# A change to a kernel

A Trainium2 kernel in raw Bass. Each change is traced through the code before it is run; then its result is given, and at the end why.

## The inputs

From the reference program:

~~~python
kernel_name = 'mk_perceiver_d2_seqx_r4_6875f8'
~~~

The reference program's inputs, by name, type and shape:

~~~text
x: float32 [2, 256, 256]
ctx_1024: float32 [2, 4096, 256]
L0_xattn_Wq: float32 [256, 512]
L0_xattn_Wk: float32 [256, 512]
L0_xattn_Wv: float32 [256, 512]
L0_xattn_Wo: float32 [512, 256]
L0_xattn_bo: float32 [256]
L0_attn_wq: float32 [256, 256]
L0_attn_wk: float32 [256, 256]
L0_attn_wv: float32 [256, 256]
L0_attn_wgq: float32 [256, 128]
L0_attn_wgk: float32 [256, 128]
L0_attn_wgv: float32 [256, 128]
L0_attn_r_out_w: float32 [128, 256]
L0_attn_gate_local_w: float32 [16, 16]
L0_attn_gate_remote_w: float32 [16, 16]
L0_attn_w_out: float32 [256, 256]
L0_ffn_gate_w: float32 [256, 8]
L0_ffn_w1: float32 [8, 256, 1024]
L0_ffn_b1: float32 [8, 1024]
L0_ffn_w2: float32 [8, 1024, 256]
L0_ffn_b2: float32 [8, 256]
L1_xattn_wq: float32 [256, 256]
L1_xattn_bq: float32 [256]
L1_xattn_wk: float32 [256, 256]
L1_xattn_bk: float32 [256]
L1_xattn_wv: float32 [256, 256]
L1_xattn_bv: float32 [256]
L1_xattn_wo: float32 [256, 256]
L1_xattn_bo: float32 [256]
L1_attn_w: float32 [256]
L1_attn_u: float32 [256]
L1_attn_mix_k: float32 [256]
L1_attn_mix_v: float32 [256]
L1_attn_mix_r: float32 [256]
L1_attn_Wk: float32 [256, 256]
L1_attn_Wv: float32 [256, 256]
L1_attn_Wr: float32 [256, 256]
L1_attn_Wo: float32 [256, 256]
L1_ffn_Wr: float32 [8, 256]
L1_ffn_W1: float32 [8, 256, 1024]
L1_ffn_W2: float32 [8, 1024, 256]
~~~

## The kernel

This version passes the check below. Parts that the changes do not touch are left out, as marked.

~~~python
import numpy as np
import concourse.bass as bass
from concourse import mybir
from contextlib import ExitStack
F32 = mybir.dt.float32
BF16 = mybir.dt.bfloat16
F32R = mybir.dt.float32r
U32 = mybir.dt.uint32
ALU = mybir.AluOpType
ACT = mybir.ActivationFunctionType
AX = mybir.AxisListType
B, S, D = 2, 256, 256
# ... lines 13 to 15 left out
CHUNK = 512
NCH = CTX // CHUNK
KT = CHUNK // 128
# ... lines 19 to 22 left out
UNITS = 4
CHUNKS = UNITS * NCH
LAG = NCH + 1
STEPS = CHUNKS + LAG
HPU0, HPU1 = 4, 8
TURNED = CHUNKS // 2
VRING = 10
ERING = LAG + 1
# ... lines 31 to 36 left out
def is_turned(g):
    return 0 <= g < CHUNKS and g // NCH % 2 == 0
def turned_up_to(g):
    return sum(is_turned(n) for n in range(g + 1))
def perceiver(nc, ins, out):
    ctx = ExitStack()
    with ctx:
# ... lines 44 to 63 left out
        def at(name, start, shape, dt=F32):
            return nc.alloc_sbuf_tensor_at(name, [128, *shape], dt, offset=base + 4 * start)
        arena = at("arena", 0, [20480])[:]
        q_hi, q_hh, q_lm = (at(f"q_{part}", 20480 + 4096 * n, [16, S], F32R) for n, part in enumerate(("hi", "hh", "lm")))
        c_hi, c_lo = (at(f"c_{part}", 32768 + 1024 * n, [2, CHUNK], F32R) for n, part in enumerate(("hi", "lo")))
        w_split = at("w_split", 34816, [4, 1024], F32R)
        wk_hi, wk_lo, wv_hi, wv_lo = (w_split[:, n, :].rearrange("p (f n) -> p f n", f=2) for n in range(4))
# ... lines 71 to 74 left out
        xn, xnT = P[:, 0, :].rearrange("p (t d) -> p t d", t=TT), P[:, 1, :].rearrange("p (f t) -> p f t", f=2)
        k0 = at("k0", 0, [LAG, HPU0, CHUNK], F32R)
        v0 = at("v0", 18432, [LAG, KT, 256])
        w0 = at("w0", 27648, [HPU0, CHUNK], F32R)
# ... lines 79 to 84 stand in the diff
        raw0 = at("raw0", 15360, [3, 2, 512])
        oT0 = qT
        wout0 = at("wout0", 34816, [4, D])
        c1 = [(at("c_hi1", 38912, [2, CHUNK], F32R), at("c_lo1", 43008, [2, CHUNK], F32R)), (c_hi, c_lo)]
        ef1 = at("ef1", 0, [ERING, 2, CHUNK], F32R)
        v1 = at("v1", 10240, [VRING, KT, 16, 17])
        st1 = at("st1", 21120, [4, CHUNK], F32R)
# ... lines 92 to 104 left out
        split_ctx = nc.dram_tensor("split_ctx", (B, NCH, 2, 128, 2 * CHUNK), F32).ap()
        bank = [ctx.enter_context(nc.psum_tensor(f"bank{i}", [128, 512], F32)) for i in (0, 1)]
        score = [ctx.enter_context(nc.psum_tensor(f"score{i}", [128, 1024], F32)) for i in range(2)]
# ... lines 108 to 115 left out
        set0 = phase("set0", "wk wv wq w0 whl qp q wo op res bias")
# ... lines 117 to 122 left out
            def n(self, key, count):
                return count + self.base[key]
# ... lines 125 to 133 left out
        CROSS = "ctx tr ch cl cw cr0 cr1 kp kh kl vp v ms red m mt mr md qh qs ql s p av st0 st1 st2 st3 acc accd d dc rd o ob"
        total0 = dict(ctx=16 * TURNED, tr=2 * TURNED, ch=2 * TURNED, cl=2 * TURNED, cw=32 * TURNED, cr0=16 * TURNED, cr1=16 * TURNED, kp=2 * CHUNKS, kh=2 * CHUNKS, kl=2 * CHUNKS,
                      vp=2 * CHUNKS, v=2 * CHUNKS, ms=8 * CHUNKS, red=8 * CHUNKS, m=UNITS, mt=UNITS, mr=UNITS, md=16 * UNITS,
                      qh=8 * UNITS, qs=0, ql=4 * UNITS, s=4 * CHUNKS, p=4 * CHUNKS, av=2 * CHUNKS, acc=6 * CHUNKS - 4, accd=2 * CHUNKS + 4,
                      st0=16 * CHUNKS, st1=16 * CHUNKS, st2=16 * CHUNKS, st3=16 * CHUNKS, d=UNITS, dc=UNITS - 1, rd=UNITS + 1, o=UNITS + 1, ob=UNITS)
        cross_sems = phase("x", CROSS)
        a0 = Phase(cross_sems, {k: 0 for k in total0})
        a1 = Phase(cross_sems, total0)
# ... lines 142 to 151 stand in the diff
        def query_bank1(j):
            return score[0][:, 0:S] if j == 0 else mix[:, 0:S]
        def query_bank(j):
            return score[1][:, 512 * j:512 * j + S] if j < 2 else mix[:, 0:S]
        def values1(u, i):
# ... lines 157 to 162 stand in the diff
            if t // NCH % 2 == 0:
                return [(), (0, 1), (), (2, 3, 4, 5), (), (), (), ()], (4, 6), 3
            return [(), (0, 1), (), (2, 3), (4, 5), (), (), ()], (5, 7), 4
        def done0(t, use):
            kind, n = use[0], int(use[1:] or 0)
            if kind == "d":
                return ("dc", (t - LAG) // NCH) if t > LAG and (t - LAG) % NCH == 0 else None
            if kind == "m":
                return ("red", 8 * (t - 1) + n + 1) if LAG <= t <= CHUNKS else None
            if kind == "t":
                return ("cl", 2 * half_index(t + 1) + n + 1) if is_turned(t + 1) else None
            return ({"k": "kl", "v": "v"}[kind], 2 * t + n + 1) if 0 <= t < CHUNKS else None
        def done1(t, use):
            kind, n = use[0], int(use[1:])
            if kind == "m":
                return ("red", 16 * (t - 1) + n + 1) if LAG <= t <= CHUNKS else None
            if not 0 <= t < CHUNKS:
                return None
            if kind == "v":
# ... lines 182 to 190 stand in the diff
            return 0 if t >= LAG else {"k0": 0, "v0": 1, "v1": 2}[use]
        def bank_of(a, t, use):
            return ring[place_of(a, t, use)]
        def freed(a, t, use):
            place, done = place_of(a, t, use), done0 if a is a0 else done1
            earlier = uses_of(a, t)[:uses_of(a, t).index(use)]
# ... lines 197 to 255 left out
        cm = once("cm", dict(a0="sp", a1="sp", b0="sp", b1="sp", h="pe", g="act", y="pe", yc="dve"), "lp t ex c xh xl pa pw pm pmc tr trc s res iota wr")
# ... lines 257 to 288 left out
        rw_y, rw_x = (at(f"rw_{k}", 3072 * n, [3, 2, B, S]) for n, k in enumerate("yx"))
        rw_e, rw_d, rw_Bc, rw_sr, rw_bv, rw_A, rw_A2, rw_B2, rw_num, rw_den, rw_out = (
            at(f"rw_{k}", 6144 + 1024 * n, [2, B, S]) for n, k in enumerate("e d Bc sr bv A A2 B2 num den out".split()))
        rw_o, rw_p, rw_q = (at(f"rw_{k}", 17408 + 1032 * n, [2, B, S + 1]) for n, k in enumerate("o p q".split()))
# ... lines 293 to 309 left out
        before = P[:, 3, 0:128]
        @program.sync
        def _(sp):
# ... lines 313 to 316 left out
            def cross0():
                a = a0
# ... lines 319 to 321 left out
                        sp.wait_ge(a["tr"], a.n("tr", 2 * half_index(g)))
                    sp.dma_start(c_in[:], chunks[half_index(g)]).then_inc(a["ctx"], 16)
                def store_split(g):
# ... lines 325 to 337 stand in the diff
                        sp.wait_ge(a["kl"], a.n("kl", 2 * g + 2))
                    if g:
                        sp.wait_ge(a["s"], a.n("s", 4 * (g - 1) + h + 1))
                    sp.dma_start(w0[0:64, h, :].bitcast(F32), k0[rows, g % LAG, h, :].bitcast(F32)).then_inc(a[f"st{h}"], 16)
                context(0)
                for n, w in ((1, "Wk"), (0, "Wq"), (2, "Wv")):
                    sp.dma_start(raw0[:, n, :, :], ins[f"L0_xattn_{w}"].rearrange("(f p) n -> p f n", p=128)).then_inc(set0[w.lower()], 16)
                sp.dma_start(row[0:1, 0:D], ins["L0_xattn_bo"].rearrange("(a n) -> a n", a=1)).then_inc(set0["bias"], 16)
                context(1)
# ... lines 347 to 352 stand in the diff
                    if is_turned(t + 2):
# ... lines 354 to 360 stand in the diff
                        sp.dma_start(wout0[:], ins["L0_xattn_Wo"].rearrange("(k p) n -> p k n", p=128)).then_inc(set0["wo"], 16)
                        attention_weights()
            def load_split1(g):
                a, (u, i) = a1, divmod(g, NCH)
                if g >= 2:
                    before_u, before_i = divmod(g - 2, NCH)
                    if before_u % 2 == 0:
                        sp.wait_ge(a["vp"], a.n("vp", values1(before_u, before_i) + 2))
                    else:
                        sp.wait_ge(a["kp"], a.n("kp", g - 1))
                for part in range(2):
                    sp.dma_start(c1[g % 2][part][:].rearrange("p f n -> p (f n)").bitcast(F32), split_ctx[u // 2, i, part]).then_inc(a[f"cr{g % 2}"], 16)
            def weights1():
                for n, w in enumerate(("w", "u", "mix_k", "mix_v", "mix_r")):
                    for f in range(2):
                        sp.dma_start(rw_vec[:, n, f:f + 1], ins[f"L1_attn_{w}"][128 * f:128 * f + 128].rearrange("(p a) -> p a", a=1)).then_inc(rw["w"], 16)
                for n, w in enumerate(("wq", "wk", "wv")):
                    sp.dma_start(nat1[:, n, :, :], ins[f"L1_xattn_{w}"].rearrange("(o p) n -> p o n", p=128)).then_inc(set1["w"], 16)
                sp.dma_start(wo_nat[:], ins["L1_xattn_wo"].rearrange("(o p) n -> p o n", p=128)).then_inc(set1["w"], 16)
                sp.wait_ge(a0["cw"], a0.n("cw", 32 * TURNED))
                load_split1(0)
                sp.dma_start(row[0:1, 0:D], ins["L1_xattn_bo"].rearrange("(a n) -> a n", a=1)).then_inc(set1["bias"], 16)
                for n, w in enumerate(("bq", "bk")):
# ... lines 384 to 392 left out
            def cross1():
                stage_free(3)
                for g in range(1, CHUNKS):
                    load_split1(g)
                    if g == LAG:
                        sp.wait_ge(set1["wop"], 2)
                        for n, w in enumerate(("Wk", "Wv", "Wr", "Wo")):
                            sp.dma_start(rw_nat[:, n], ins[f"L1_attn_{w}"].rearrange("(o p) n -> p o n", p=128)).then_inc(rw["w"], 16)
            def attention_weights():
                for n, w in enumerate(("wq", "wk", "wv")):
                    sp.dma_start(la_wqkv[:, n], ins[f"L0_attn_{w}"].rearrange("(f p) n -> p f n", p=128)).then_inc(la["w"], 16)
                for n, w in enumerate(("wgq", "wgk", "wgv")):
# ... lines 405 to 410 left out
                for n, w in enumerate(("gate_local_w", "gate_remote_w")):
# ... lines 412 to 462 left out
        def _(pool):
# ... lines 464 to 517 left out
            def cross1():
# ... lines 519 to 521 left out
                pool.memset(v1[:, :, :, :, 16:17], 1.0).then_inc(set1["ones"], 1)
                pool.wait_ge(set1["ones"], 1)
                def queries(u):
                    if u >= 2:
                        pool.wait_ge(a["s"], a.n("s", 8 * NCH * (u - 1)))
                    for k in range(4):
                        pool.wait_ge(a["qh"], a.n("qh", 8 * u + 2 * k + 2))
                        for block in (0, 2):
                            if u or k or block:
                                pool.wait_ge(a["qs"], a.n("qs", 8 * u + 2 * k + block // 2))
                            pool.tensor_copy(qs1[32 * block:32 * block + 32, u % 2, 2 * k:2 * k + 2, :],
                                             masked_queries1(u)[32 * k:32 * k + 32, 2 * k:2 * k + 2, :].bitcast(F32)).then_inc(a["qs"], 1)
                    pool.wait_ge(a["qs"], a.n("qs", 8 * u + 8))
                def stage_keys(g, k):
# ... lines 536 to 540 left out
                    for block, part in ((0, 0), (1, 0), (2, 1)):
                        pool.tensor_copy(st1[32 * block:32 * block + 32, k, :], ef1[rows, g % ERING, part, :].bitcast(F32)).then_inc(a[f"st{k}"], 16)
# ... lines 543 to 551 left out
                queries(0)
                high_queries(1)
                for g in range(CHUNKS):
                    if g % NCH == 2 and g // NCH + 1 < UNITS:
                        queries(g // NCH + 1)
# ... lines 557 to 614 left out
        def _(act):
# ... lines 616 to 624 left out
            def turned(n):
                ln = LN[n]
                act.wait_ge(ln["tr"], ln.n("tr", 1))
                act.activation(xnT[:, 0, :], bank[0][:], ACT.Copy).then_inc(ln["xT"], 1)
            def layer_norm(n):
                deviation(n)
                turned(n)
            def context_high(g, f):
                a = a0
# ... lines 634 to 640 stand in the diff
                for f in range(2):
                    context_high(0, f)
                act.wait_ge(set0["wk"], 16)
                act.activation(wk_hi, raw0[:, 1, :, :], ACT.Copy).then_inc(set0["w0"], 1)
                turned(0)
                act.wait_ge(set0["wv"], 16)
                act.activation(wv_hi, raw0[:, 2, :, :], ACT.Copy).then_inc(set0["w0"], 1)
            def cross0():
                a = a0
                def weights_of(u):
                    return unit_of(u)[1]
                def scaled_queries(j):
                    b, n = divmod(j, 4)
                    act.wait_ge(set0["qp"], j + 1)
                    act.activation(qT[:, n, S * b:S * b + S], query_bank(j), ACT.Copy, scale=64 ** -0.5).then_inc(set0["q"], 1)
                def queries(u, h):
                    b, half = unit_of(u)
                    rows = slice(64 * (h % 2), 64 * (h % 2) + 64)
                    act.wait_ge(set0["q"], min(2 * u + 2, 8))
                    if u == 3 and h == 0:
                        act.wait_ge(a["s"], a.n("s", 4 * NCH))
                    for dst in (slice(0, 64), slice(64, 128)):
                        act.activation(qh0[dst, u % 3, h, :], qT[rows, 2 * half + h // 2, S * b:S * b + S], ACT.Copy).then_inc(a["qh"], 1)
# ... lines 664 to 672 left out
                def keys(g, n):
                    src = bank_of(a, g, f"k{n}")
                    act.wait_ge(a["kp"], a.n("kp", 2 * g + n + 1))
                    act.activation(k0[0:64, g % LAG, 2 * n, :], src[0:64], ACT.Copy)
                    act.activation(k0[64:128, g % LAG, 2 * n + 1, :], src[64:128], ACT.Copy).then_inc(a["kh"], 1)
                def values(g, n):
                    act.wait_ge(a["vp"], a.n("vp", 2 * g + n + 1))
                    act.activation(v0[:, g % LAG, 2 * n:2 * n + 2, :].rearrange("p k d -> p (k d)"), bank_of(a, g, f"v{n}")[:],
                                   ACT.Copy).then_inc(a["v"], 1)
                def shift_row(u):
                    if u:
                        act.wait_ge(a["md"], a.n("md", 16 * u))
                    act.wait_ge(a["mt"], a.n("mt", u + 1))
                    act.activation(shift[0:8, :], score[1][0:8, 0:128], ACT.Copy).then_inc(a["mr"], 1)
                    act.wait_ge(a["mr"], a.n("mr", u + 1))
                    act.dma_start(ql0[64:65, u % 2, :, :].rearrange("a h q -> a (h q)").bitcast(F32), shift[0:8, :].bitcast(F32)).then_inc(a["md"], 16)
                def mixed(u):
                    b, half = unit_of(u)
                    act.wait_ge(a["av"], a.n("av", 2 * NCH * (u + 1)))
                    act.activation(oT0[:, 2 * half:2 * half + 2, S * b:S * b + S], mix[:].rearrange("p (n q) -> p n q", n=2),
                                   ACT.Copy).then_inc(a["ob"], 1)
                def sums(u):
                    act.wait_ge(a["d"], a.n("d", u + 1))
                    if u:
                        act.wait_ge(a["o"], a.n("o", u))
# ... lines 698 to 709 stand in the diff
                        for h in range(HPU0):
                            weights(g, h)
                    if t < CHUNKS:
                        for n in range(2):
                            keys(t, n)
                    if 1 <= t <= 6:
                        scaled_queries(t + 1)
                    if t % NCH == 0 and 0 < t <= CHUNKS:
# ... lines 718 to 729 stand in the diff
                act.activation(shift[0:1, 0:1], ones[0:1, 0:1], ACT.Sqrt)
                for n in range(3):
                    act.wait_ge(set1["wT"], n + 1)
                    pt = score[n // 2][:, 512 * (n % 2):512 * (n % 2) + 512]
                    if n == 2:
                        act.activation(wqT1[:], pt.rearrange("p (f n) -> p f n", f=2), ACT.Copy).then_inc(set1["wTc"], 1)
                    else:
                        hi = (wk_hi, wv_hi)[n]
                        act.activation(hi[:, :, 0:256], pt.rearrange("p (f n) -> p f n", f=2), ACT.Copy).then_inc(set1["w0"], 1)
            def cross1():
# ... lines 740 to 747 left out
                def keys(g):
                    half = unit_of(g // NCH)[1]
                    act.wait_ge(a["kp"], a.n("kp", g + 1))
                    act.activation(ef1[:, g % ERING, 0, :], bank_of(a, g, "k0")[:], ACT.Identity, bias=bias[:, 2 + half:3 + half]).then_inc(a["kh"], 1)
                def values(u, i, n):
                    count = values1(u, i) + n + 1
                    act.wait_ge(a["vp"], a.n("vp", count))
                    act.activation(v1[:, (NCH * (u // 2) + i) % VRING, 2 * n:2 * n + 2, :, 0:16],
                                   bank_of(a, NCH * u + i, f"v{n}")[:].rearrange("p (k h d) -> p k h d", k=2, h=16), ACT.Copy).then_inc(a["v"], 1)
                def shift_row(u):
                    if u:
                        act.wait_ge(a["md"], a.n("md", 16 * u))
                    act.wait_ge(a["mt"], a.n("mt", u + 1))
                    act.activation(shift[0:16, :], score[1][0:16, 0:128], ACT.Copy).then_inc(a["mr"], 1)
                    act.wait_ge(a["mr"], a.n("mr", u + 1))
                    act.dma_start(qs1[96:97, u % 2, :, :].rearrange("a h q -> a (h q)").bitcast(F32), shift[0:16, :].bitcast(F32)).then_inc(a["md"], 16)
                def mixed(u):
                    b, half = unit_of(u)
                    act.wait_ge(a["av"], a.n("av", 8 * NCH * (u + 1)))
                    act.activation(oT1[:, 2 * half:2 * half + 2, S * b:S * b + S], mix[:].rearrange("p (n q) -> p n q", n=2),
                                   ACT.Copy).then_inc(a["ob"], 1)
                def sums(u):
# ... lines 770 to 772 left out
                    act.activation(den1[:], score[1][:, 0:512].rearrange("p (n q) -> p n q", n=2), ACT.Copy).then_inc(a["dc"], 1)
                for t in range(STEPS):
                    g = t - LAG
                    u, i = divmod(t, NCH)
                    if g < 0:
                        keys(t)
                        if u % 2 == 0:
                            values(u, i, 0)
                            values(u, i, 1)
                        if t in (4, 5):
                            act.wait_ge(set1["wop"], t - 3)
                            act.activation(wout1[:, 2 * (t - 4):2 * (t - 4) + 2, :], mix[:].rearrange("p (k n) -> p k n", k=2), ACT.Copy).then_inc(set1["wTc"], 1)
                        if t == NCH:
                            shift_row(0)
# ... lines 787 to 792 left out
                    for n in range(8):
                        weights(g, n)
                        if t < CHUNKS:
                            if n == slots_of(t)[2] and (i or u % 2 == 0):
                                keys(t)
                            if i and n in (5, 7) and u % 2 == 0:
                                values(u, i, n // 2 - 2)
                    if i == 0:
                        if t <= CHUNKS:
                            shift_row(u - 1)
# ... lines 803 to 806 left out
                        if t < CHUNKS and u % 2 == 0:
                            values(u, i, 0)
                            values(u, i, 1)
            def local_attention():
                act.wait_ge(la["pd"], 1)
                for f in range(2):
                    act.wait_ge(la["pj"], 2 * f + 1)
                    act.activation(la_QT[:, f, :], score[f][:, 0:TOK], ACT.Copy).then_inc(la["pa"], 1)
                    act.wait_ge(la["pj"], 2 * f + 2)
                    act.activation(la_KT[:, f, WIN:], score[f][:, TOK:2 * TOK], ACT.Copy).then_inc(la["pa"], 1)
                    act.wait_ge(la["pa"], 3 * f + 1)
                    act.activation(la_Qm[:, 4 * f, :, 0, :], la_QT[:, f, :].rearrange("p (n q) -> p n q", q=WIN), ACT.Copy, scale=la_maskq[:, 0:1]).then_inc(la["pa"], 1)
                act.wait_ge(la["pj"], 5)
                act.activation(la_GQT[:], bank[2][:], ACT.Copy).then_inc(la["pa"], 1)
                act.wait_ge(la["gp"], 1)
                act.activation(la_gate[:], bank[3][:, 384:512].rearrange("p (n w a) -> p n w a", w=2, a=PAIRS), ACT.Sigmoid).then_inc(la["ga"], 1)
                for n in range(2):
                    act.wait_ge(la["pv"], 3 + n)
                    act.activation(la_V[:, 4 + 2 * n:6 + 2 * n, :, 0:HD], bank[2 + n][:].rearrange("p (w h d) -> p w h d", w=2, d=HD), ACT.Copy).then_inc(la["pa"], 1)
                def exponentials(n):
# ... lines 827 to 830 left out
                    for k in range(PAIRS):
                        part = la_S[:, n % 3, 128 * k:128 * k + 128]
                        last = act.activation(part, part, ACT.Exp, bias=la_m[:, n % 3, k:k + 1])
                    last.then_inc(la["e"], 1)
                def turned_context(n):
# ... lines 836 to 839 left out
                    act.activation(la_cT[:, blk // 2 % 2, :, WIN * (blk % 2):WIN * (blk % 2) + WIN],
                                   bank[1][:, 128 * (blk % 2):128 * (blk % 2) + 128].rearrange("p (r q) -> p r q", r=2), ACT.Copy).then_inc(la["ctc"], 1)
                exponentials(0)
                for n in range(len(LA_UNITS)):
# ... lines 844 to 847 left out
                    for k in range(2):
                        act.wait_ge(la["tr"], 2 * n + k + 1)
                        act.activation(la_PT[:, n % 2, 512 * k:512 * k + 512], bank[2 + k][:], ACT.Copy).then_inc(la["pt"], 1)
# ... lines 851 to 853 left out
            def dense_mixture():
                def high_w1(e):
                    act.wait_ge(em["w"], em.n("w", 16 * e + 16))
                    act.wait_ge(em["h"], em.n("h", FM * e))
                    act.activation(w1_hi, w1raw, ACT.Copy).then_inc(em["w1h"], 1)
                def expert(e, last=False):
                    for m in range(FM):
# ... lines 861 to 863 left out
                        if m == 1:
                            act.wait_ge(em["w2"], em.n("w2", 16 * e + 16))
                            act.wait_ge(em["y"], em.n("y", TT * e))
                            act.activation(w2_hi, w2raw, ACT.Copy).then_inc(em["w2h"], 1)
# ... lines 868 to 878 left out
            def rwkv():
# ... lines 880 to 883 left out
                for n in range(3):
                    for f in range(2):
                        act.activation(rw_y[:, n, f, :, 1:S], xt[:, f, :, 0:S - 1], ACT.Copy, scale=rw_rest[:, n, f:f + 1]).then_inc(rw["y"], 1)
# ... lines 887 to 898 left out
            def chunk_mixture():
                act.wait_ge(LN[5]["xn"], LN[5].n("xn", TT))
                act.activation(xn_hi, xn, ACT.Copy).then_inc(cm["xh"], 1)
                act.wait_ge(cm["t"], cm.n("t", 1))
                act.activation(tw[:, 1, :], tw[:, 0, :], ACT.Exp).then_inc(cm["ex"], 1)
                for n in range(4):
                    act.wait_ge(cm["pm"], cm.n("pm", n + 1))
                    act.activation(permT[:, n // 2, 512 * (n % 2):512 * (n % 2) + 512], score[n // 2][:, 512 * (n % 2):512 * (n % 2) + 512],
                                   ACT.Copy).then_inc(cm["pmc"], 1)
# ... lines 908 to 943 left out
        def _(pe):
# ... lines 945 to 952 left out
            def turn(g, f):
                a = a0
                if f == 0:
                    pe.wait_ge(a["ctx"], a.n("ctx", 16 * half_index(g) + 16))
                dst = place_free(a, g - 1, f"t{f}")
                for k in range(KT):
                    last = nc.tensor.transpose(dst[:, 128 * k:128 * k + 128], c_in[:, k, 128 * f:128 * f + 128], ident[:])
                last.then_inc(a["tr"], 1)
            def place_free(a, t, use):
                before_it = freed(a, t, use)
                if before_it:
                    pe.wait_ge(a[before_it[0]], a.n(*before_it))
                return bank_of(a, t, use)
            def three(dst, pairs):
                for n, (l, r) in enumerate(pairs):
                    last = mm(dst, l, r, start=(n == 0), stop=(n == len(pairs) - 1))
                return last
            def project(dst, cols_of_k, hi, lo, wk):
                (k_hi, k_lo), cols = wk, cols_of_k
                return three(dst, [(w[:, f, cols], v[:, f, :]) for f in range(2) for w, v in ((k_hi, hi), (k_hi, lo), (k_lo, hi))])
            def project_values(dst, k, hi, lo, cols):
                keys = slice(128 * k, 128 * k + 128)
                return three(dst, [(v[:, f, keys], w[:, f, cols]) for f in range(2) for v, w in ((hi, wv_hi), (hi, wv_lo), (lo, wv_hi))])
# ... lines 976 to 981 stand in the diff
                a = a0
                def scores(g, h):
                    u, i = divmod(g, NCH)
# ... lines 985 to 992 left out
                    for k in range(KT):
                        o, keys = score[h % 2][:, S * k:S * k + S], slice(128 * k, 128 * k + 128)
                        mm(o, k0[:, g % LAG, h, keys], qh0[:, u % 3, h, :], start=True, stop=False)
                        last = mm(o, w0[0:65, h, keys], ql0[0:65, u % 2, h, :], start=False, stop=True)
                    last.then_inc(a["s"], 1)
                def maxima(g, h):
# ... lines 999 to 1003 left out
                    early = g + 1 < LAG
                    if early and 4 * g + h >= 2:
                        pe.wait_ge(a["red"], a.n("red", 8 * g + 2 * h - 2))
                    for q in range(2):
                        dst = score[h % 2][:, 512 * q:512 * q + 512] if early else place_free(a, g + 1, f"m{2 * h + q}")[:]
                        mm(dst, qh0[:, u % 3, h, 128 * q:128 * q + 128], k0[:, g % LAG, h, :], start=True, stop=True).then_inc(a["ms"], 1)
                def mixture(g, n):
                    u, i = divmod(g, NCH)
                    if i == 0 and n == 0:
                        if u == 0:
                            pe.wait_ge(set0["q"], 8)
# ... lines 1015 to 1018 left out
                    for k in range(KT):
                        for j in range(2):
                            h = 2 * n + j
                            last = mm(mix[64 * j:64 * j + 64, S * n:S * n + S], v0[:, g % LAG, k, 64 * h:64 * h + 64],
                                      P[:, h, S * k:S * k + S], start=False, stop=False, skip_group_check=True, tile_position=(0, 64 * j))
                    last.then_inc(a["av"], 1)
                def keys(g, n):
                    half = unit_of(g // NCH)[1]
                    if n == 0 and is_turned(g):
                        pe.wait_ge(a["cl"], a.n("cl", 2 * half_index(g) + 2))
                    elif n == 0:
# ... lines 1030 to 1041 stand in the diff
                    if u:
                        pe.wait_ge(a["p"], a.n("p", 4 * NCH * u))
                    nc.tensor.transpose(score[1][0:8, 0:128], mneg[:, 0:8], ident[:]).then_inc(a["mt"], 1)
                def sums(u):
# ... lines 1046 to 1048 left out
                    dst = place_free(a, NCH * (u + 1) + LAG, "d")
                    for h in range(HPU0):
                        n, j = divmod(h, 2)
                        for k in range(2):
                            last = mm(dst[64 * j:64 * j + 64, S * n:S * n + S], ones[:, 0:64], sum0[:, h, S * k:S * k + S],
                                      start=(k == 0), stop=(k == 1), tile_position=(0, 64 * j))
                    last.then_inc(a["d"], 1)
                def queries(j):
                    b, n = divmod(j, 4)
                    if j > 2:
                        pe.wait_ge(set0["q"], j)
                    for f in range(2):
                        last = mm(query_bank(j), raw0[:, 0, f, 128 * n:128 * n + 128], xnT[:, f, S * b:S * b + S], start=(f == 0), stop=(f == 1))
                    last.then_inc(set0["qp"], 1)
                pe.wait_ge(set0["whl"], 1)
                for t in range(STEPS):
                    g = t - LAG
                    if t == 1:
                        pe.wait_ge(set0["q"], 2)
                    if g > 0 and g % NCH == 0:
                        sums(g // NCH - 1)
                    for h in range(HPU0):
                        if g >= 0:
                            scores(g, h)
                        if 1 <= t <= CHUNKS:
                            maxima(t - 1, h)
# ... lines 1075 to 1082 stand in the diff
                            keys(t, 1)
                        if t % NCH == 0 and t <= CHUNKS:
                            shift_row(t // NCH - 1)
                        mixture(g, 0)
                        mixture(g, 1)
                    if t == 0:
                        pe.wait_ge(set0["wq"], 16)
                        pe.wait_ge(LN[0]["xT"], LN[0].n("xT", 2))
# ... lines 1091 to 1103 stand in the diff
                pe.wait_ge(set0["bias"], 16)
                output(set0, a, oT0, wout0, sums)
            def output(setup, a, oT, wout, sums):
                def bias_row(n):
# ... lines 1108 to 1141 left out
            def cross1():
                a = a1
                def queries(j):
                    b, n = divmod(j, 2)
                    if j >= 2:
                        pe.wait_ge(set1["q"], j)
                    for f in range(2):
                        last = mm(query_bank1(j), wqT1[:, f, 128 * n:128 * n + 128], xnT[:, f, S * b:S * b + S], start=(f == 0), stop=(f == 1))
                    last.then_inc(set1["qp"], 1)
                def output_weights(j):
# ... lines 1152 to 1156 left out
                    for k in (2 * j, 2 * j + 1):
                        for o in range(2):
                            last = nc.tensor.transpose(mix[:, 256 * (k % 2) + 128 * o:256 * (k % 2) + 128 * o + 128],
# ... lines 1160 to 1178 left out
                def maxima(g, h):
# ... lines 1180 to 1184 left out
                    early = g + 1 < LAG
                    if early and 8 * g + h >= 2:
                        pe.wait_ge(a["red"], a.n("red", 16 * g + 2 * h - 2))
                    for q in range(2):
                        dst = score[h % 2][:, 512 * q:512 * q + 512] if early else place_free(a, g + 1, f"m{2 * h + q}")[:]
                        mm(dst, masked_queries1(u)[:, h, 128 * q:128 * q + 128], ef1[:, g % ERING, 0, :], start=True, stop=True).then_inc(a["ms"], 1)
# ... lines 1191 to 1208 left out
                def keys(g, products=range(6)):
                    half, (hi, lo) = unit_of(g // NCH)[1], c1[g % 2]
                    cols = slice(128 * half, 128 * half + 128)
                    for k in products:
                        f, (w, c) = k // 3, ((wk_hi, hi), (wk_hi, lo), (wk_lo, hi))[k % 3]
                        if k == 0:
                            pe.wait_ge(a[f"cr{g % 2}"], a.n(f"cr{g % 2}", 32 * (g // 2) + 32))
                            place_free(a, g, "k0")
                        last = mm(bank_of(a, g, "k0")[:], w[:, f, cols], c[:, f, :], start=(k == 0), stop=(k == 5))
                        if k == 5:
                            last.then_inc(a["kp"], 1)
                def values(g, n):
                    dst = place_free(a, g, f"v{n}")
                    for k in (2 * n, 2 * n + 1):
                        last = project_values(dst[:, 256 * (k % 2):256 * (k % 2) + 256], k, *c1[g % 2], slice(0, 256))
                    last.then_inc(a["vp"], 1)
                def shift_row(u):
                    pe.wait_ge(a["m"], a.n("m", u + 1))
                    if u:
                        pe.wait_ge(a["p"], a.n("p", 8 * NCH * u))
                    nc.tensor.transpose(score[1][0:16, 0:128], mneg[:, 0:16], ident[:]).then_inc(a["mt"], 1)
# ... lines 1230 to 1306 left out
            def local_attention():
                pe.wait_ge(la["w"], 432)
                pe.wait_ge(LN[1]["xT"], LN[1].n("xT", 2))
                def project(dst, pairs):
                    for k, (l, r) in enumerate(pairs):
                        last = mm(dst, l, r, start=(k == 0), stop=(k == len(pairs) - 1))
                    return last
                def values(n):
                    if n == 2:
                        pe.wait_ge(la["ga"], 1)
                    for k in range(2):
                        w = 2 * n + k
                        if w:
                            last = project(bank[n][:, 256 * k:256 * k + 256],
                                           [(xnT[:, f, WIN * (w - 1):WIN * (w + 1)], la_wqkv[:, 2, f, :]) for f in range(2)])
                        else:
                            for r in range(2):
                                for f in range(2):
                                    mm(bank[0][64 * r:64 * r + 64, 0:256], xnT[:, f, 0:WIN], la_wqkv[:, 2, f, :], start=(f == 0), stop=(f == 1), tile_position=(0, 64 * r))
                    last.then_inc(la["pv"], 1)
# ... lines 1327 to 1335 left out
                def scores(n):
                    kind, k = LA_UNITS[n]
                    dst = score[n % 2]
# ... lines 1339 to 1349 left out
                def turn(n):
                    pe.wait_ge(la["e"], n + 1)
                    for k in range(2):
                        if n:
                            pe.wait_ge(la["pt"], 2 * n - 1 + k)
                        else:
                            pe.wait_ge(la["pa"], 8 + k)
                        for j in range(4):
                            last = nc.tensor.transpose(bank[2 + k][:, 128 * j:128 * j + 128],
                                                       la_S[:, n % 3, 512 * k + 128 * j:512 * k + 128 * j + 128], ident[:])
                        last.then_inc(la["tr"], 1)
# ... lines 1361 to 1408 left out
                for f in range(2):
                    for w in range(2):
                        project(score[f][:, TOK * w:TOK * w + TOK], [(la_wqkv[:, w, k, 128 * f:128 * f + 128], xnT[:, k, :]) for k in range(2)]).then_inc(la["pj"], 1)
                project(bank[2][:], [(la_wg[:, 0, f, :], xnT[:, f, :]) for f in range(2)]).then_inc(la["pj"], 1)
# ... lines 1413 to 1578 left out
            turn(0, 0)
            turn(0, 1)
# ... lines 1581 to 1601 left out
        def _(dve):
# ... lines 1603 to 1625 left out
                dve.wait_ge(ln["tr"], ln.n("tr", 1))
                v.tensor_copy(xnT[:, 1, :], bank[1][:]).then_inc(ln["xT"], 1)
                dve.wait_ge(ln["xT"], ln.n("xT", 2))
            def layer_norm(n):
# ... lines 1630 to 1636 stand in the diff
                dve.wait_ge(a["ms"], a.n("ms", per_chunk * g + 2 * h + 2))
                v.tensor_reduce(mx[:, 0, g, 2 * h:2 * h + 2], score[h % 2][:].rearrange("p (q k) -> p q k", q=2), AX.X, ALU.max).then_inc(a["red"], 2)
            def low_weights(setup, n, lo, src, hi):
                dve.wait_ge(setup["w0"], n + 1)
                v.tensor_tensor(lo, src, hi.bitcast(F32), ALU.subtract).then_inc(setup["whl"], 1)
# ... lines 1642 to 1657 left out
            def cross0():
                a = a0
                def reduce(g, h):
                    u, i = divmod(g, NCH)
                    for q in range(2):
                        n = 2 * h + q
                        dve.wait_ge(a["ms"], a.n("ms", 8 * g + n + 1))
                        v.tensor_reduce(mx0[:, u % 2, i, n:n + 1], bank_of(a, g + 1, f"m{n}")[:], AX.X, ALU.max).then_inc(a["red"], 1)
# ... lines 1666 to 1670 left out
                def low_keys(g, n):
                    src = bank_of(a, g, f"k{n}")
                    dve.wait_ge(a["kh"], a.n("kh", 2 * g + n + 1))
                    v.tensor_tensor(k0[64:128, g % LAG, 2 * n, :], src[0:64], k0[0:64, g % LAG, 2 * n, :].bitcast(F32), ALU.subtract)
                    v.tensor_tensor(k0[0:64, g % LAG, 2 * n + 1, :], src[64:128], k0[64:128, g % LAG, 2 * n + 1, :].bitcast(F32),
                                    ALU.subtract).then_inc(a["kl"], 1)
                def low_queries(u, h):
                    b, half = unit_of(u)
                    rows = slice(64 * (h % 2), 64 * (h % 2) + 64)
# ... lines 1680 to 1702 left out
                        dve.wait_ge(a["accd"], a.n("accd", 2 * g + 1))
                        v.tensor_tensor(sum0[:, 3, :], sum0[:, 3, :], high, ALU.add).then_inc(a["accd"], 1)
                def context_of(g):
# ... lines 1706 to 1713 stand in the diff
                    for h in range(HPU0):
                        if LAG <= t <= CHUNKS:
# ... lines 1716 to 1726 stand in the diff
                        divide(a, g // NCH - 1, oT0, den0[:]).then_inc(a["o"], 1)
                    if g == CHUNKS - 1:
                        for h in (1, 2, 3):
                            last_sums(h)
                    elif g >= 0:
                        sums(g)
                    if is_turned(t + 1):
# ... lines 1734 to 1739 left out
                residual(set0)
# ... lines 1741 to 1744 left out
            def weights1():
                for n, (lo, hi) in enumerate(((wk_lo, wk_hi), (wv_lo, wv_hi))):
                    low_weights(set1, n, lo[:, :, 0:256], score[0][:, 512 * n:512 * n + 512].rearrange("p (f n) -> p f n", f=2), hi[:, :, 0:256])
            def cross1():
                a = a1
                def scaled_queries(j):
                    b, n = divmod(j, 2)
                    dve.wait_ge(set1["qp"], j + 1)
                    v.tensor_scalar(qT1[:, n, S * b:S * b + S], query_bank1(j), bias[:, n:n + 1], 16 ** -0.5, ALU.add, ALU.mult).then_inc(set1["q"], 1)
# ... lines 1754 to 1758 left out
                def low_queries(u, h):
                    b, half = unit_of(u)
                    rows = slice(32 * (h // 2), 32 * (h // 2) + 32)
# ... lines 1762 to 1766 left out
                def reduce(g, h):
                    u, i = divmod(g, NCH)
                    for q in range(2):
                        n = 2 * h + q
                        dve.wait_ge(a["ms"], a.n("ms", 16 * g + n + 1))
                        v.tensor_reduce(mx1[:, u % 2, i, n:n + 1], bank_of(a, g + 1, f"m{n}")[:], AX.X, ALU.max).then_inc(a["red"], 1)
# ... lines 1773 to 1777 left out
                def low_keys(g):
                    half = unit_of(g // NCH)[1]
                    dve.wait_ge(a["kh"], a.n("kh", g + 1))
                    v.scalar_tensor_tensor(out=ef1[:, g % ERING, 1, :], in0=bank_of(a, g, "k0")[:], scalar=bias[:, 2 + half:3 + half],
# ... lines 1782 to 1789 left out
                def finish_part(u, part, h):
                    b, half = unit_of(u)
                    den = den1[:].rearrange("p n q -> p (n q)")
                    if part == 1:
# ... lines 1794 to 1799 left out
                    if part == 2 and h % 4 == 1:
# ... lines 1801 to 1805 left out
                    if part == 3 and h % 4 == 1:
# ... lines 1807 to 1811 left out
                scaled_queries(0)
                high_queries(0)
                for t in range(STEPS):
                    g = t - LAG
                    u, i = divmod(t, NCH)
                    for h in range(HPU1):
                        if LAG <= t <= CHUNKS:
                            reduce(t - 1, h)
                        if 1 <= t < LAG:
                            reduce_early(a, mx1, 16, t - 1, h)
                        if (t < LAG and h == 1) or ((i or u % 2 == 0) and LAG <= t < CHUNKS and h == slots_of(t)[2] + 1):
# ... lines 1823 to 2014 left out
            def rwkv():
# ... lines 2016 to 2034 left out
                def states(m):
                    values = by_batch(rw_product(1, m))
# ... lines 2037 to 2047 left out
                    v.tensor_tensor(rw_bv[:, m], rw_Bc[:, m], values, ALU.mult).then_inc(rw["ad"], 1)
# ... lines 2049 to 2149 left out
~~~

## The check

Each version is built for the chip and then run in the instruction-level simulator with its race detector on. The run must end, and the outputs must be finite and agree with the reference within bounds. A version can fail by a data race, a semaphore race, a deadlock, NaN or inf, wrong values, a read of memory that it has not written, or a refusal by the build. The simulator fills memory that was never written with NaN and refuses most reads of bytes that still belong to an earlier tile. The race detector takes semaphore waits and drains, with what follows from them, as order. Queue order serves between TensorE's matmuls and transposes, except in the row-tile case below; on another engine it does not order a compute instruction's write after an earlier compute instruction's read, whatever the distance. It also counts as data races, when nothing orders them, two engines on one PSUM bank and 32-partition quadrant, reads included; two matmuls from different row tiles of one tiling mode into one bank and quadrant; and two Pool instructions in which different Q7 cores both read or both write the same 16 partitions, the cores being counted from each operand's start partition. A wait on an engine's compute instruction covers its earlier compute instructions. Most reads of SBUF or PSUM bytes last written under another tensor's name are refused, padding included.

## Change 1, to the kernel above

~~~diff
--- before.py
+++ after.py
@@ -79,6 +79,7 @@
         sum0 = at("sum0", 29696, [HPU0, 512])
         qh0 = at("qh0", 31744, [3, HPU0, S], F32R)
         c_hi0, c_lo0 = c0 = [at(f"c_{part}0", 41984 + 1024 * n, [2, CHUNK], F32R) for n, part in enumerate(("hi", "lo"))]
+        c_first = [at(f"c_first_{part}", 46080 + 1024 * n, [2, CHUNK], F32R) for n, part in enumerate(("hi", "lo"))]
         ql0 = at("ql0", 48128, [2, HPU0, S], F32R)
         den0 = at("den0", 50176, [2, S])
         mx0 = at("mx0", 50688, [2, NCH, 8])
@@ -142,10 +143,12 @@
         ln_counts = dict(var=1, std=1, xn=TT, tr=1, xT=2)
         ln_sems = {k: sem(f"ln_{k}") for k in ln_counts}
         LN = [Phase(ln_sems, {k: n * total for k, total in ln_counts.items()}) for n in range(6)]
-        ring = (bank[0], bank[2], bank[3])
         mix = bank[1]
+        ring = (bank[0], bank[2], bank[3], mix)
         order0 = ["d", *(f"m{n}" for n in range(8)), "k0", "k1", "v0", "v1", "t0", "t1"]
+        opening0 = ["k0", "k1", "t0", "t1", "v0", "v1"]
         place0 = {use: n % 3 for n, use in enumerate(order0)}
+        in_ring = {use: n for n, use in enumerate(("k0", "k1", "t0", "t1", "v1"))}
         order1 = [*(f"m{n}" for n in range(16)), "k0", "v0", "v1"]
         def output_bank(n):
             return bank[2 + n][:, 0:D] if n < 2 else score[0][:, 512 * (n - 2):512 * (n - 2) + D]
@@ -157,6 +160,8 @@
             return 2 * (NCH * (u // 2) + i)
         def masked_queries1(u):
             return qm1[:] if u % 2 == 0 else qm1b[:, :, 256:512]
+        def split0(g):
+            return c_first if g <= NCH and g % 2 == 0 else c0
         def slots_of(t):
             if t >= CHUNKS or t % (2 * NCH) == NCH:
                 return [()] * 8, (4, 6), 3
@@ -182,9 +187,13 @@
                 return ("v", values1(t // NCH, t % NCH) + n + 1) if t // NCH % 2 == 0 else None
             return ("kl", t + 1)
         def uses_of(a, t):
-            return order0 if a is a0 else order1
+            if a is a0:
+                return opening0 if 0 <= t < NCH else order0
+            return order1
         def place_of(a, t, use):
             if a is a0:
+                if 0 <= t < NCH:
+                    return 3 if use == "v0" else (5 * t + in_ring[use] + 1) % 3
                 return place0[use]
             if use[0] == "m":
                 return 1 + int(use[1:]) % 2
@@ -325,13 +334,13 @@
                     u, i = divmod(g, NCH)
                     sp.wait_ge(a["cl"], a.n("cl", 2 * half_index(g) + 2))
                     for part in range(2):
-                        sp.dma_start(split_ctx[u // 2, i, part], c0[part][:].rearrange("p f n -> p (f n)").bitcast(F32)).then_inc(a["cw"], 16)
+                        sp.dma_start(split_ctx[u // 2, i, part], split0(g)[part][:].rearrange("p f n -> p (f n)").bitcast(F32)).then_inc(a["cw"], 16)
                 def load_split(g):
                     u, i = divmod(g, NCH)
-                    sp.wait_ge(a["vp"], a.n("vp", 2 * g))
+                    sp.wait_ge(a["vp"], a.n("vp", 2 * (g if g > NCH + 1 else g - 1)))
                     sp.wait_ge(a["cw"], a.n("cw", 32 * turned_up_to(g)))
                     for part in range(2):
-                        sp.dma_start(c0[part][:].rearrange("p f n -> p (f n)").bitcast(F32), split_ctx[u // 2, i, part]).then_inc(a[f"cr{g % 2}"], 16)
+                        sp.dma_start(split0(g)[part][:].rearrange("p f n -> p (f n)").bitcast(F32), split_ctx[u // 2, i, part]).then_inc(a[f"cr{g % 2}"], 16)
                 def stage_keys(g, h):
                     rows = slice(64 * (h % 2), 64 * (h % 2) + 64)
                     if h == 0:
@@ -347,6 +356,8 @@
                 store_split(0)
                 for t in range(STEPS):
                     g = t - LAG + 1
+                    if t == NCH:
+                        load_split(t + 1)
                     if 0 <= g < CHUNKS:
                         for h in range(HPU0):
                             stage_keys(g, h)
@@ -354,7 +365,7 @@
                         context(t + 2)
                     if is_turned(t + 1):
                         store_split(t + 1)
-                    if t + 1 < CHUNKS and not is_turned(t + 1):
+                    if t + 1 < CHUNKS and not is_turned(t + 1) and t != NCH:
                         load_split(t + 1)
                     if t == CHUNKS:
                         sp.wait_ge(a["vp"], a.n("vp", 2 * CHUNKS))
@@ -634,7 +645,7 @@
                 act.wait_ge(a["tr"], a.n("tr", 2 * half_index(g) + f + 1))
                 if f == 0 and is_turned(g - 1):
                     act.wait_ge(a["cw"], a.n("cw", 32 * turned_up_to(g - 1)))
-                act.activation(c_hi0[:, f, :], bank_of(a, g - 1, f"t{f}")[:], ACT.Copy).then_inc(a["ch"], 1)
+                act.activation(split0(g)[0][:, f, :], bank_of(a, g - 1, f"t{f}")[:], ACT.Copy).then_inc(a["ch"], 1)
             def weights0():
                 act.activation(bias[:, 0:TT], ones[:, 0:TT], ACT.Sqrt)
                 deviation(0)
@@ -698,12 +709,6 @@
                     act.activation(den0[:], bank[0][:].rearrange("p (n q) -> p n q", n=2), ACT.Copy).then_inc(a["dc"], 1)
                 for t in range(STEPS):
                     g = t - LAG
-                    if t == 1:
-                        scaled_queries(0)
-                        scaled_queries(1)
-                        act.wait_ge(set0["q"], 2)
-                        for h in range(HPU0):
-                            queries(0, h)
                     if g > 0 and g % NCH == 0:
                         sums(g // NCH - 1)
                     if g >= 0:
@@ -718,12 +723,27 @@
                         shift_row(t // NCH - 1)
                     if g >= 0 and g % NCH == NCH - 1:
                         mixed(g // NCH)
-                    if t < CHUNKS:
+                    if t == 0:
+                        scaled_queries(0)
+                        scaled_queries(1)
+                        queries(0, 0)
+                    if t < NCH:
+                        if is_turned(t + 1):
+                            for f in range(2):
+                                context_high(t + 1, f)
+                        values(t, 0)
+                        if t == 0:
+                            queries(0, 1)
+                        values(t, 1)
+                        if t == 0:
+                            queries(0, 2)
+                            queries(0, 3)
+                    elif t < CHUNKS:
                         for n in range(2):
                             values(t, n)
-                    if is_turned(t + 1):
-                        for f in range(2):
-                            context_high(t + 1, f)
+                        if is_turned(t + 1):
+                            for f in range(2):
+                                context_high(t + 1, f)
                     if t % NCH in (2, 3, 4, 5) and t // NCH + 1 < UNITS:
                         queries(t // NCH + 1, t % NCH - 2)
             def weights1():
@@ -976,6 +996,8 @@
             def clear_mix(a, u):
                 if u:
                     pe.wait_ge(a["ob"], a.n("ob", u))
+                elif a is a0:
+                    pe.wait_ge(a["v"], a.n("v", 2 * NCH))
                 for n in range(4):
                     mm(mix[:, 128 * n:128 * n + 128], zeros[:], zeros[:], start=(n == 0), stop=False, skip_group_check=True)
             def cross0():
@@ -1030,12 +1052,12 @@
                         pe.wait_ge(a[f"cr{g % 2}"], a.n(f"cr{g % 2}", 32 * (half_index(g) // 2) + 32))
                     dst = place_free(a, g, f"k{n}")
                     tile = 128 * (2 * half + n)
-                    project(dst[:], slice(tile, tile + 128), *c0, (wk_hi, wk_lo)).then_inc(a["kp"], 1)
+                    project(dst[:], slice(tile, tile + 128), *split0(g), (wk_hi, wk_lo)).then_inc(a["kp"], 1)
                 def values(g, n):
                     half = unit_of(g // NCH)[1]
                     dst = place_free(a, g, f"v{n}")
                     for k in (2 * n, 2 * n + 1):
-                        last = project_values(dst[:, 256 * (k % 2):256 * (k % 2) + 256], k, *c0, slice(256 * half, 256 * half + 256))
+                        last = project_values(dst[:, 256 * (k % 2):256 * (k % 2) + 256], k, *split0(g), slice(256 * half, 256 * half + 256))
                     last.then_inc(a["vp"], 1)
                 def shift_row(u):
                     pe.wait_ge(a["m"], a.n("m", u + 1))
@@ -1075,8 +1097,6 @@
                         if g < 0 and h:
                             if h < 3:
                                 keys(t, h - 1)
-                            if h == 3 and t == NCH:
-                                shift_row(0)
                     if g >= 0:
                         if t < CHUNKS:
                             keys(t, 0)
@@ -1091,13 +1111,21 @@
                         queries(0)
                         queries(1)
                     if 1 <= t <= 6:
+                        pe.wait_ge(a["v"], a.n("v", 2 * t - 1))
                         queries(t + 1)
+                    if t < NCH and is_turned(t + 1):
+                        turn(t + 1, 0)
+                        turn(t + 1, 1)
                     if t < CHUNKS:
                         if t == 0:
                             pe.wait_ge(set0["whl"], 2)
+                        if 1 <= t <= 6:
+                            pe.wait_ge(set0["q"], t + 2)
                         values(t, 0)
+                        if t == NCH:
+                            shift_row(0)
                         values(t, 1)
-                    if is_turned(t + 1):
+                    if t >= NCH and is_turned(t + 1):
                         turn(t + 1, 0)
                         turn(t + 1, 1)
                 pe.wait_ge(set0["wo"], 16)
@@ -1630,7 +1658,7 @@
                 normalise(n)
                 turned(n)
             def context_low(g, f):
-                a, (hi, lo) = a0, c0
+                a, (hi, lo) = a0, split0(g)
                 dve.wait_ge(a["ch"], a.n("ch", 2 * half_index(g) + f + 1))
                 v.tensor_tensor(lo[:, f, :], bank_of(a, g - 1, f"t{f}")[:], hi[:, f, :].bitcast(F32), ALU.subtract).then_inc(a["cl"], 1)
             def reduce_early(a, mx, per_chunk, g, h):
@@ -1706,8 +1734,8 @@
                     for f in range(2):
                         context_low(g, f)
                 context_of(0)
+                low_weights(set0, 0, wk_lo, raw0[:, 1, :, :], wk_hi)
                 turned(0)
-                low_weights(set0, 0, wk_lo, raw0[:, 1, :, :], wk_hi)
                 low_weights(set0, 1, wv_lo, raw0[:, 2, :, :], wv_hi)
                 for t in range(STEPS):
                     g = t - LAG
@@ -1716,11 +1744,11 @@
                             reduce(t - 1, h)
                         if 1 <= t < LAG:
                             reduce_early(a, mx0, 8, t - 1, h)
-                        if t < LAG and h in (1, 2):
+                        if t < NCH and h in (1, 2):
                             low_keys(t, h - 1)
                     if t % NCH == 0 and 0 < t <= CHUNKS:
                         maximum(t // NCH - 1)
-                    if LAG <= t < CHUNKS:
+                    if NCH <= t < CHUNKS:
                         low_keys(t, 0)
                         low_keys(t, 1)
                     if g > 0 and g % NCH == 0:
~~~

### Trace

1. Hunks in order.
- New `c_first` tensors at word offsets 46080 and 47104, 1024 words each.
- `ring` gains `mix` (bank 1) as entry 3; new `opening0` and `in_ring`.
- `split0(g)`: `c_first` for even g up to NCH, else `c0`.
- `uses_of` and `place_of`: a new placement for 0 <= t < NCH.
- SP: store and load go through `split0`; the `vp` threshold in `load_split` changes; `load_split(NCH + 1)` moves ahead of `stage_keys`.
- ACT: `context_high` writes through `split0`; first queries move to t = 0; `context_high(t + 1)` goes ahead of `values` for t < NCH.
- PE: `clear_mix` waits `v`; operands through `split0`; `shift_row(0)` goes between the two `values`; new waits on `v` and `q`; turns go ahead of `values` for t < NCH.
- DVE: `context_low` through `split0`; `low_weights` 0 ahead of `turned(0)`; `low_keys(NCH)` goes after `maximum`.

2. Constants. `k0` spans 0 to 18432 at 2048 words per slot, so LAG = 9, NCH = 8, CHUNKS = 32. Units 0 and 2 are turned; chunks 8..15 and 24..31 are loaded. `c_lo0` ends at 44032 and `ql0` starts at 48128, so the new tensors end exactly at `ql0`. The gap of 4096 words matches `P` (4 rows of 1024), though its placing line is left out; if it lies there, `c_first` covers P rows 2 and 3, while `xn` and `xnT` are rows 0 and 1. Layer norm 0's scratch is also left out.

3. Does P's later use collide with `c_first`? Its last user is chunk 8, read by PE `keys` and `values` at t = 8. P's first softmax weights belong to g = 0 at t = 9, after `scores(0, h)`, which PE issues after `values(8, 1)`. Chunk 6's store is covered by the `cw` wait of 256 in `load_split(8)`, then `cr0`, PE and `s`. The wait in `weights` is left out, but P needs those scores. The full row (4 blocks of 256) is written before `mixture` reads it, so the tensor-name rule holds too.

4. Split buffer reuse. Chunk g in 2..7 overwrites chunk g-2's buffer. `context_high(g)` waits `tr` for turn(g), now issued at t = g-1 before `values(g-1)` but after `values(g-2, 1)`. The last reader is done, and chunk g-1 is in the other pair. The store is covered by `cw` >= 32g. Could store(g) help meet that count? It waits `cl` >= 2g+2, which needs `context_high(g)` first, so no. `context_low` follows through `ch`. At g = 16 the turn is again after `values(15)`, so single `c0` is safe.

5. Loads. `load_split(8)` waits `vp` >= 14: chunk 6, last reader of `c_first`, is done. `load_split(9)` waits 16: chunk 7, last reader of `c0`, is done. `load_split(10)` waits 20, chunk 9. Loads 8 and 9 may be in flight together, but use `cr0` and `cr1`; load 10 reuses `cr0` only after PE waited for load 8. The Trainium skill's DMA page warns that two transfers in flight on one semaphore make a count ambiguous; here the two parts of a load do share one, but PE waits for their total of 32. At t = 8 the skipped final call matches the early one, so load 9 is issued once.

6. Ring places for t < 8 are (5t + n + 1) % 3 in the order k0, k1, t0, t1, v1.
- t = 0: k0 bank 2, k1 bank 3, t0 bank 0, t1 bank 2, v1 bank 3.
- Turn(0) at t = -1 used bank 2 and bank 3 through `place0`; k0 and k1 wait `cl` 1 and 2.
- t0 has no earlier ring use of bank 0, but layer norm's transpose was there. PE has passed `LN[0]["xT"]` >= 2, counting ACT's read of bank 0 and DVE's of bank 1. That also closes `values(0, 0)` into bank 1.
- t1 waits `kl` 1; v1 waits `kl` 2.
- t = 1: k0 bank 0 (cl 3), k1 bank 2 (cl 4), t0 bank 3 (v 2), t1 bank 0 (kl 3), v1 bank 2 (kl 4).
PE issues in the order `opening0` lists. The search body of `freed` is left out; these are the preceding uses it has to find.

7. Seam. At t = 7: k0 bank 0, k1 bank 2, v1 bank 2, no turn. v1 at t = 6 held bank 3. At t = 8, k0 takes bank 0 after `kl` 15, k1 takes bank 2 after `v` 16, v0 takes bank 3. Its last use is two steps back (v 14); does a one-step search miss it? The `v` >= 16 wait for k1 stands earlier on PE and covers it. v1 takes bank 0 after `kl` 17. At t = 9: m0 bank 2 after kl 18, m1 bank 3 after v 17, m2 bank 0 after v 18.

8. Bank 1 holds both v0 and queries 2..7. At t = 1..6 PE waits `v` >= 2t-1, exactly ACT's copy of `values(t-1, 0)`, then writes query t+1. Before `values(t, 0)` it waits `q` >= t+2, exactly `scaled_queries(t + 1)`. At t = 7 the last q wait was 8, and the previous v0 gives v 13 through `freed`. `clear_mix` at t = 9 waits v >= 16. No PE write meets an ACT read in that bank.

9. Moved first queries. `query_bank(0)` and `(1)` are in score[1]. PE waits `q` >= 2 at t = 1 before `maxima(0, 1)` writes there. `queries(0, h)` itself waits `q` >= 2, so ACT's read of qT is ordered. The `qh` count stays 8. At t = 2 unit 1 needs q >= 4, and `scaled_queries(3)` has just made it 4.

10. Cycles at t = 0. ACT: keys, scaled queries, `context_high(1)`. PE turn(1, 1) needs `kl` 1, which DVE makes after ACT's keys. `cw` 32 needs `cl` 2 from `context_of(0)`. `context(1)` needs only turn(0). Values need `whl` 2; ACT's second weight copy follows its `turned(0)`, and DVE's moved `low_weights` 0 needs only w0 = 1, made before ACT's `turned(0)`. At t = 1, turn(2, 1) needs kl 3, after `reduce_early(0, 1)`, whose maxima PE has already issued; v1 needs kl 4, after `reduce_early(0, 2)`, also fed. No cycle.

11. Cycles at t = 8. PE issues all maxima, both keys and `values(8, 0)`, none needing new `kl` beyond 16. DVE finishes its reductions and `maximum(0)`, giving `m` 1; PE's `shift_row(0)` gives `mt`; ACT, past its keys, takes it. `values(8, 1)` waits kl 17 from DVE, whose `kh` 17 ACT gave before `shift_row`. SP's `load_split(9)` before `stage_keys` needs vp 16 and the `cw` 256 that `load_split(8)` has already waited for. `shift_row(0)` overwrites score[1] after the last early reduction, because `m` follows it. No cycle.

12. Forecast: a pass. The riskiest new access is v0 in bank 1 beside the query products, closed by `pe.wait_ge(a["v"], a.n("v", 2 * t - 1))` and `pe.wait_ge(set0["q"], t + 2)`. What remains uncertain is the left-out use of the `c_first` bytes before t = 0 and the body of `freed`.

Verdict before the run: it passes the check (chance of passing: 83 in 100).

### Result

The version passed the check.

## Why change 1 passed

A near version failed with a data race:

~~~text
PsumBankConflict: PSUM bank conflict (core 0): PE WRITE(bank1) and the earlier Activation READ(bank1) both use PSUM bank 1, partitions 0-31, and nothing orders them: the earlier instruction is Activation instruction #33 and engine PE is only synchronized with Activation instructions through #32.
Prior Instruction I-2426 : ACT Activation wait:S[x_vp]>=3 out=[dt.float32@v0_61_set+1024:[[9216, 128], [1, 512]]] in=[dt.float32@bank1_set:[[512, 128], [1, 512]], 0, 1, 0] func=ActivationFunctionType.Copy  update:S[x_v]++1
[cut]
~~~

From that version to this one:

~~~diff
--- before.py
+++ after.py
@@ -1112,4 +1112,5 @@
                         queries(1)
                     if 1 <= t <= 6:
+                        pe.wait_ge(a["v"], a.n("v", 2 * t - 1))
                         queries(t + 1)
                     if t < NCH and is_turned(t + 1):
~~~

The riskiest change puts both early value products and query products in bank 1. `place_of` gives v0 place 3, which is `mix`, for t < 8, and `query_bank(j)` for j >= 2 is also `mix[:, 0:S]`. `queries(t + 1)` writes without `place_free`. Its own guard, `set0["q"]` >= j for j > 2, orders the previous query copy, not ACT's copy of `values(t - 1, 0)`.

`pe.wait_ge(a["v"], a.n("v", 2 * t - 1))` orders that copy, because `values(t - 1, 0)` brings v to 2(t - 1) + 1. In the other direction `set0["q"]` >= t + 2 holds `values(t, 0)` until the copy of query t + 1 is done.

The near version lacks only the v wait. Its ACT read waits x_vp >= 3 and writes v0 at offset 1024, which is slot 1: `values(1, 0)`. The PE instruction is not named; it is likely `queries(3)` at t = 2, where the removed wait would have required v >= 3. PE was ordered only through ACT #32, and the reader is #33.

The deciding rule is in the stated check and the message: two engines on one bank and quadrant need order. The Trainium skill's PSUM page gives the same hazard on trn2. The pass itself shows nothing about a chip.

The trace in hindsight. The forecast was right. Step 8 decided it, and step 12 named the exact line the near version lacks. Recounted: v 2t - 1, q t + 2, ring places at t = 0, 1, 7 and 8, and vp 14, 16 and 20 all agree with the code. Steps 2 and 3 rested on the left-out placement of `P` and the left-out wait in `weights`; steps 6 and 7 on the left-out body of `freed`. The pass settles these for the checker only. Step 10 did not test the new v and q waits for a cycle: v 2t - 1 needs products PE issued one step earlier and, ahead of that copy on ACT, `context_high(t)` with its `tr` and `cw` waits, and q t + 2 needs `queries(t + 1)`, issued just before.

To carry over. When a PSUM bank starts to serve a second kind of product, check each writer that bypasses the ring's release logic: it must be ordered after the other kind's last reader, by a wait or drain that covers that reader, in both directions, with the counts worked out.
